# Storing the last chunk's dot products to DRAM from two DMA queues (SP and Activation)

A Trainium2 kernel in raw Bass, reviewed for correctness before it was run.

## The reference

~~~python
import numpy as np
import jax
import jax.numpy as jnp
def _softmax(x, axis=-1):
    return jax.nn.softmax(x, axis=axis)
def _gelu(x):
    return jax.nn.gelu(x, approximate=True)
def _silu(x):
    return jax.nn.silu(x)
def _sigmoid(x):
    return jax.nn.sigmoid(x)
def _layernorm(x, axis=-1, eps=1e-05):
    m = jnp.mean(x, axis=axis, keepdims=True)
    v = jnp.var(x, axis=axis, keepdims=True)
    return (x - m) / jnp.sqrt(v + eps)
def _scatter_add(tgt, idx, src, axis=0):
    return tgt.at[idx].add(src)
def _segment_sum(src, seg, n):
    return jax.ops.segment_sum(src, seg, n)
kernel_name = 'mk_dlrm_tower_d1_rec_r8_2b71e3'
def setup_inputs(seed: int=0):
    np.random.seed(seed)
    _w = jnp.asarray
    def _rec_inputs():
        import jax
        import jax.numpy as jnp
        _tk = jax.random.key(seed)
        ids = jnp.stack([jax.random.randint(jax.random.fold_in(_tk, 200 + f), (2048,), 0, v, jnp.int32) for f, v in enumerate([1000, 1000, 125000, 1250, 1000, 12500, 12500, 12500, 1000, 1000, 1000, 12500, 1000, 1250, 12500, 12500, 1000, 1250, 12500, 1000, 12500, 1000, 12500, 1250, 1000, 1000])], axis=1)
        tbl_0 = 0.05 * jax.random.normal(jax.random.fold_in(_tk, 500 + 0), (1000, 128), jnp.float32)
        tbl_1 = 0.05 * jax.random.normal(jax.random.fold_in(_tk, 500 + 1), (1000, 128), jnp.float32)
        tbl_2 = 0.05 * jax.random.normal(jax.random.fold_in(_tk, 500 + 2), (125000, 128), jnp.float32)
        tbl_3 = 0.05 * jax.random.normal(jax.random.fold_in(_tk, 500 + 3), (1250, 128), jnp.float32)
        tbl_4 = 0.05 * jax.random.normal(jax.random.fold_in(_tk, 500 + 4), (1000, 128), jnp.float32)
        tbl_5 = 0.05 * jax.random.normal(jax.random.fold_in(_tk, 500 + 5), (12500, 128), jnp.float32)
        tbl_6 = 0.05 * jax.random.normal(jax.random.fold_in(_tk, 500 + 6), (12500, 128), jnp.float32)
        tbl_7 = 0.05 * jax.random.normal(jax.random.fold_in(_tk, 500 + 7), (12500, 128), jnp.float32)
        tbl_8 = 0.05 * jax.random.normal(jax.random.fold_in(_tk, 500 + 8), (1000, 128), jnp.float32)
        tbl_9 = 0.05 * jax.random.normal(jax.random.fold_in(_tk, 500 + 9), (1000, 128), jnp.float32)
        tbl_10 = 0.05 * jax.random.normal(jax.random.fold_in(_tk, 500 + 10), (1000, 128), jnp.float32)
        tbl_11 = 0.05 * jax.random.normal(jax.random.fold_in(_tk, 500 + 11), (12500, 128), jnp.float32)
        tbl_12 = 0.05 * jax.random.normal(jax.random.fold_in(_tk, 500 + 12), (1000, 128), jnp.float32)
        tbl_13 = 0.05 * jax.random.normal(jax.random.fold_in(_tk, 500 + 13), (1250, 128), jnp.float32)
        tbl_14 = 0.05 * jax.random.normal(jax.random.fold_in(_tk, 500 + 14), (12500, 128), jnp.float32)
        tbl_15 = 0.05 * jax.random.normal(jax.random.fold_in(_tk, 500 + 15), (12500, 128), jnp.float32)
        tbl_16 = 0.05 * jax.random.normal(jax.random.fold_in(_tk, 500 + 16), (1000, 128), jnp.float32)
        tbl_17 = 0.05 * jax.random.normal(jax.random.fold_in(_tk, 500 + 17), (1250, 128), jnp.float32)
        tbl_18 = 0.05 * jax.random.normal(jax.random.fold_in(_tk, 500 + 18), (12500, 128), jnp.float32)
        tbl_19 = 0.05 * jax.random.normal(jax.random.fold_in(_tk, 500 + 19), (1000, 128), jnp.float32)
        tbl_20 = 0.05 * jax.random.normal(jax.random.fold_in(_tk, 500 + 20), (12500, 128), jnp.float32)
        tbl_21 = 0.05 * jax.random.normal(jax.random.fold_in(_tk, 500 + 21), (1000, 128), jnp.float32)
        tbl_22 = 0.05 * jax.random.normal(jax.random.fold_in(_tk, 500 + 22), (12500, 128), jnp.float32)
        tbl_23 = 0.05 * jax.random.normal(jax.random.fold_in(_tk, 500 + 23), (1250, 128), jnp.float32)
        tbl_24 = 0.05 * jax.random.normal(jax.random.fold_in(_tk, 500 + 24), (1000, 128), jnp.float32)
        tbl_25 = 0.05 * jax.random.normal(jax.random.fold_in(_tk, 500 + 25), (1000, 128), jnp.float32)
        _rk = jax.random.fold_in(_tk, 7)
        r_dense_features = -0.000520686 + 1.00062 * jax.random.normal(jax.random.fold_in(_rk, 101), (2048, 128), jnp.float32)
        W_top1 = 0.0405887 * jax.random.normal(jax.random.fold_in(_tk, 801), (607, 512), jnp.float32)
        W_top2 = 0.0441942 * jax.random.normal(jax.random.fold_in(_tk, 802), (512, 256), jnp.float32)
        W_top3 = 0.0625 * jax.random.normal(jax.random.fold_in(_tk, 803), (256, 1), jnp.float32)
        b_top1 = jnp.zeros((512,), jnp.float32)
        b_top2 = jnp.zeros((256,), jnp.float32)
        return (r_dense_features, ids, tbl_0, tbl_1, tbl_2, tbl_3, tbl_4, tbl_5, tbl_6, tbl_7, tbl_8, tbl_9, tbl_10, tbl_11, tbl_12, tbl_13, tbl_14, tbl_15, tbl_16, tbl_17, tbl_18, tbl_19, tbl_20, tbl_21, tbl_22, tbl_23, tbl_24, tbl_25, W_top1, b_top1, W_top2, b_top2, W_top3)
    r_dense_features, ids, tbl_0, tbl_1, tbl_2, tbl_3, tbl_4, tbl_5, tbl_6, tbl_7, tbl_8, tbl_9, tbl_10, tbl_11, tbl_12, tbl_13, tbl_14, tbl_15, tbl_16, tbl_17, tbl_18, tbl_19, tbl_20, tbl_21, tbl_22, tbl_23, tbl_24, tbl_25, W_top1, b_top1, W_top2, b_top2, W_top3 = _rec_inputs()
    def _L0_rec_setup():
        import jax, jax.numpy as jnp
        import numpy as np
        B, F, D = (2048, 26, 128)
        key = jax.random.key(seed)
        k1, k2 = jax.random.split(key)
        dense_features = jax.random.normal(k1, (B, D), dtype=jnp.float32)
        sparse_values = jax.random.normal(k2, (B, F, D), dtype=jnp.float32)
        return {'dense_features': dense_features, 'sparse_values': sparse_values}
    _L0_rec_all = _L0_rec_setup()
    _L0_rec_in = {k: v for k, v in _L0_rec_all.items() if k in ()}
    del _L0_rec_all
    return {'r_dense_features': r_dense_features, 'ids': ids, 'tbl_0': tbl_0, 'tbl_1': tbl_1, 'tbl_2': tbl_2, 'tbl_3': tbl_3, 'tbl_4': tbl_4, 'tbl_5': tbl_5, 'tbl_6': tbl_6, 'tbl_7': tbl_7, 'tbl_8': tbl_8, 'tbl_9': tbl_9, 'tbl_10': tbl_10, 'tbl_11': tbl_11, 'tbl_12': tbl_12, 'tbl_13': tbl_13, 'tbl_14': tbl_14, 'tbl_15': tbl_15, 'tbl_16': tbl_16, 'tbl_17': tbl_17, 'tbl_18': tbl_18, 'tbl_19': tbl_19, 'tbl_20': tbl_20, 'tbl_21': tbl_21, 'tbl_22': tbl_22, 'tbl_23': tbl_23, 'tbl_24': tbl_24, 'tbl_25': tbl_25, 'W_top1': W_top1, 'b_top1': b_top1, 'W_top2': W_top2, 'b_top2': b_top2, 'W_top3': W_top3}
def reference(r_dense_features, ids, tbl_0, tbl_1, tbl_2, tbl_3, tbl_4, tbl_5, tbl_6, tbl_7, tbl_8, tbl_9, tbl_10, tbl_11, tbl_12, tbl_13, tbl_14, tbl_15, tbl_16, tbl_17, tbl_18, tbl_19, tbl_20, tbl_21, tbl_22, tbl_23, tbl_24, tbl_25, W_top1, b_top1, W_top2, b_top2, W_top3):
    import jax
    import jax.numpy as jnp
    def _L0_rec_ref(dense_features, sparse_values):
        import jax, jax.numpy as jnp
        import numpy as np
        B, F, D = (2048, 26, 128)
        sd = jnp.einsum('bfd,bd->bf', sparse_values, dense_features)
        ss = jnp.einsum('bfd,bgd->bfg', sparse_values, sparse_values)
        iu, ju = jnp.triu_indices(F, k=1)
        pairs = ss[:, iu, ju]
        return jnp.concatenate([dense_features, sd, pairs], axis=1)
    e = jnp.stack([tbl_0[ids[:, 0]], tbl_1[ids[:, 1]], tbl_2[ids[:, 2]], tbl_3[ids[:, 3]], tbl_4[ids[:, 4]], tbl_5[ids[:, 5]], tbl_6[ids[:, 6]], tbl_7[ids[:, 7]], tbl_8[ids[:, 8]], tbl_9[ids[:, 9]], tbl_10[ids[:, 10]], tbl_11[ids[:, 11]], tbl_12[ids[:, 12]], tbl_13[ids[:, 13]], tbl_14[ids[:, 14]], tbl_15[ids[:, 15]], tbl_16[ids[:, 16]], tbl_17[ids[:, 17]], tbl_18[ids[:, 18]], tbl_19[ids[:, 19]], tbl_20[ids[:, 20]], tbl_21[ids[:, 21]], tbl_22[ids[:, 22]], tbl_23[ids[:, 23]], tbl_24[ids[:, 24]], tbl_25[ids[:, 25]]], axis=1)
    z = _L0_rec_ref(r_dense_features, e)
    z = z.reshape(z.shape[0], -1)
    h = jnp.concatenate([z, r_dense_features], axis=1)
    h = jnp.maximum(h @ W_top1 + b_top1, 0.0)
    h = jnp.maximum(h @ W_top2 + b_top2, 0.0)
    y = h @ W_top3
    return y
_drawn_inputs = setup_inputs
def setup_inputs(seed=0):
    import zlib
    import numpy as np
    out = dict(_drawn_inputs(seed))
    spreads = {'b_top1': (0.0, 0.1), 'b_top2': (0.0, 0.1)}
    factors = {}
    for name, (base, spread) in spreads.items():
        noise = np.random.default_rng([zlib.crc32(name.encode()), seed]).standard_normal(out[name].shape)
        drawn = base * np.exp(spread * noise) if base else spread * noise
        out[name] = jnp.asarray(drawn.astype(out[name].dtype))
    for name, factor in factors.items():
        out[name] = (out[name] * factor).astype(out[name].dtype)
    return out
~~~

## The kernel before

This version passed the check below.

~~~python
import concourse.bass as bass
from concourse import mybir
from concourse.alu_op_type import AluOpType as ALU
from contextlib import ExitStack
import itertools
B, F, D = 2048, 26, 128
ROWS = [1000, 1000, 125000, 1250, 1000, 12500, 12500, 12500, 1000, 1000, 1000, 12500, 1000,
        1250, 12500, 12500, 1000, 1250, 12500, 1000, 12500, 1000, 12500, 1250, 1000, 1000]
N1, N2 = 512, 256
P = 128
NF = F + 1
SMALL = min(ROWS)
LOOKUPS = (12, 11, 11, 11)
NO = min(LOOKUPS)
ONEHOT = [f for f in range(F) if ROWS[f] == SMALL][:max(LOOKUPS)]
GATHERED = [f for f in range(F) if f not in ONEHOT]
CH = 256
TILES = CH // P
NCH = B // CH
BOTH = 2 * CH
NPAIR = NCH // 2
Q = 4
NI = NF
QS = CH // Q
PACK = 2
TILE = P // (Q // PACK)
ALONE = len(GATHERED) // 2
UNITS = 2 * ALONE + 1
UNIT = [GATHERED[2 * u:2 * u + 2] for u in range(ALONE)]
ODD = ONEHOT[NO]
RING = 6
RPP = 8
TP = SMALL // RPP
PARTS = 4
PROWS = RPP // PARTS
PLACES = 3
IDSLOTS = 6
RAWS = 8
GPU = 8
GUNITS = QS // GPU
NJ = NF - 1
PAIRS = NF * (NF - 1) // 2
DIST = NF // 2
ZC = -(-PAIRS // P)
ZR = PAIRS // ZC
ZI = ZR // DIST
LAYER2 = 4
EXTRA = LOOKUPS[0] + 2
HALF = RPP * D // 2
WARM = 24
FIRST = ("i0 a0 b0 i1 s1 l0 c0 i2 s2 l1 c1 i3 s3 r0 l2 c2 i4 s4 r1 l3 c3 i5 s5 r2 l4 c4 s6 i6 r3 l5 c5 s7 i7 r4 "
         "l6 c6 s8 i8 r5 l7 c7 s9 i9 r6 f l8 c8 s10 i10 l9 c9 s11 i11 r8 l10 c10 r9 j0 l11 c11 e0 e1 e2 e3 r10 j1 "
         "e4 e5 g j2 e6 e7 r11 j3 j4 j5")
SECOND = ("l0 q12 l1 q13 l2 q14 d0 d1 d2 d3 d4 d5 d6 c0 d7 c1 c2 r0 o0 o1 o2 r1 o3 r2 o4 "
          "r3 i6 l3 c3 r4 i7 l4 c4 r5 i8 l5 c5 i9 l6 c6 r6 i10 l7 c7 r7 f l8 c8 r8 l9 c9 r9 l10 c10 r10 "
          "j0 m0 g m1 e0 e1 r11 e2 e3 e4 e5 e6 e7 r12 m2 j1 m3 r13 j2 j3 m4 r14 j4 j5")
LEAD = "l0 l1 r0 o0 o1 r1 d0 d1 d2 d3 d4 d5 d6 c0 d7 c1 r2 o2 r3 o3 o4 r4 "
THIRD = (LEAD + "l2 c2 l3 c3 r5 i6 l4 c4 r6 i7 l5 c5 i8 r7 f l6 c6 i9 l7 c7 r8 i10 l8 c8 r9 l9 c9 l10 c10 r10 "
         "j0 m0 g m1 r11 e0 e1 e2 e3 r12 e4 e5 e6 e7 r13 m2 j1 m3 r14 j2 j3 m4 j4 j5")
LAST = (LEAD + "l2 c2 l3 c3 r5 i6 l4 c4 r6 i7 l5 c5 i8 r7 f l6 c6 i9 l7 c7 r8 i10 l8 c8 r9 l9 c9 r10 g l10 c10 r11 "
        "m0 m1 r12 e0 e1 e2 e3 r13 e4 e5 e6 e7 r14")
TAIL = "k2 k3 k4 d0 d1 d2 d3 d4 d5 d6 d7 o0 o1 o2 o3 o4 m0 m1 m2 m3 m4"
ORDER = [FIRST, SECOND, THIRD, LAST, TAIL]
WEIGHT_DMAS = ZC + 6
DMA = 16
def steps(order):
    return [(step[0], int(step[1:] or 0)) for step in order.split()]
def looked(j):
    return sum(LOOKUPS[:j])
def unit_no(j, u):
    return UNITS * j - (j > 0) + u - (j == 0 and u > ALONE)
def pair(row):
    i, d = divmod(row, DIST)
    if i == NF - 1:
        return NJ - DIST + d, NF - 1
    i, j = divmod(i * (NJ + 1) + d + 1, NJ)
    return min(i, j), max(i, j)
assert sorted(pair(row) for row in range(PAIRS)) == [(a, b) for a in range(NF) for b in range(a + 1, NF)]
Z_DMAS = ZC + 2
def dlrm_tower(nc, dense_t, dense_f, idx, ids_t, tables, w1, b1, w2, b2, w3, y):
    fp32, fp32r, i32, i16 = mybir.dt.float32, mybir.dt.float32r, mybir.dt.int32, mybir.dt.int16
    ACT = mybir.ActivationFunctionType
    dots_dram = nc.dram_tensor("dots_scratch", (2, NI * (NJ + 1), CH), fp32, kind="Internal").ap()
    ctx = ExitStack()
    with ctx:
        def sb(name, shape, dt):
            return ctx.enter_context(nc.sbuf_tensor(name, shape, dt))
        def ps(name, shape, dt):
            return ctx.enter_context(nc.psum_tensor(name, shape, dt))
        def sem(name):
            return ctx.enter_context(nc.semaphore(name))
        feat = sb("feat", [P, 2, CH, NF], fp32)
        table_hi = sb("table_hi", [P, NO + 1, RPP * D], fp32r)
        table_lo = sb("table_lo", [P, NO + 1, RPP * D], fp32r)
        onehot = sb("onehot", [P, PLACES, PROWS, BOTH], fp32r)
        ids_bc = sb("ids_bc", [P, IDSLOTS, BOTH], i16)
        rows = sb("rows", [P, RING, 2, TILES, D], fp32)
        dense_sb = sb("dense_sb", [P, CH], fp32)
        idx_sb = sb("idx_sb", [P, 2, UNITS * 2 * TILES], i32)
        dots = sb("dots", [P, PACK * NJ * QS], fp32)
        zt = sb("zt", [P, ZC + 1, CH], fp32)
        w1_sb = sb("w1_sb", [P, ZC + 1, N1], fp32)
        w2_sb = sb("w2_sb", [P, N1 // P, N2], fp32)
        w3_sb = sb("w3_sb", [P, N2], fp32)
        b1_sb = sb("b1_sb", [P, N1 // P], fp32)
        b2_sb = sb("b2_sb", [P, N2], fp32)
        h1 = sb("h1", [P, N1 // P, CH], fp32)
        h2 = sb("h2", [P, TILES, N2], fp32)
        y_sb = sb("y_sb", [P, B // P], fp32)
        row_i = sb("row_i", [P, 1], i32)
        row_f = sb("row_f", [P, 1], fp32)
        ident = sb("ident", [P, P], fp32)
        diag = h1[:, 2, 0:P].bitcast(i32)
        w1_dense2 = h1[:, 0:2, :].rearrange("p a b -> p (a b)")
        def raw_table(u):
            slot = u % RAWS
            if slot < 3:
                return dots[:, slot * RPP * D:(slot + 1) * RPP * D]
            if slot == 3:
                return zt[:].rearrange("p c b -> p (c b)")
            if slot == 4:
                return h1[:].rearrange("p c b -> p (c b)")
            if slot == 7:
                return w2_sb[:].rearrange("p c n -> p (c n)")
            return w1_sb[:, 2 * (slot - 5):2 * (slot - 4), :].rearrange("p c n -> p (c n)")
        tr_ps = ps("tr_ps", [P, 2, 2, CH], fp32)
        oh_ps = ps("oh_ps", [P, 2, BOTH], fp32)
        dot_ps = ps("dot_ps", [P, 2, 512], fp32)
        mlp_ps = ps("mlp_ps", [P, 2, 512], fp32)
        idx_loaded = [sem(f"idx_loaded{p}") for p in range(2)]
        ids_loaded = [sem(f"ids_loaded{s}") for s in range(IDSLOTS)]
        rows_loaded = [sem(f"rows_loaded{s}") for s in range(RING)]
        dense_loaded = sem("dense_loaded")
        table_loaded = [sem(f"table_loaded{u}") for u in range(NO + 1)]
        dense_out = sem("dense_out")
        weights_loaded = sem("weights_loaded")
        iotas_made = sem("iotas_made")
        ids_shifted = sem("ids_shifted")
        row_f_made = sem("row_f_made")
        ident_made = sem("ident_made")
        warmed = sem("warmed")
        half_loaded = sem("half_loaded")
        half_hi_made = sem("half_hi_made")
        half_lo_made = sem("half_lo_made")
        hi_made = sem("hi_made")
        lo_made = sem("lo_made")
        w1_summed = sem("w1_summed")
        onehot_made = sem("onehot_made")
        onehot_read = sem("onehot_read")
        transposed = sem("transposed")
        transposed_out = sem("transposed_out")
        looked_up_out = sem("looked_up_out")
        dots_done = sem("dots_done")
        dots_out_act = sem("dots_out_act")
        dots_out_dve = sem("dots_out_dve")
        dots_stored = sem("dots_stored")
        z_loaded = [sem(f"z_loaded{p}") for p in range(2)]
        l1_done = sem("l1_done")
        h1_made = sem("h1_made")
        l2_done = sem("l2_done")
        h2_made = sem("h2_made")
        y_made = sem("y_made")
        y_stored = sem("y_stored")
        def onehot_part(m, part):
            return onehot[0:TP, (PARTS * m + part) % PLACES]
        def lookup_out(m):
            if m == EXTRA:
                return mlp_ps[:, 0, :]
            return oh_ps[:, (m - (m > EXTRA)) % 2, :]
        def feat_view(par, fs):
            v = feat[:, par].rearrange("p b f -> p f b")
            return v[:, fs[0] + 1:fs[-1] + 2:max(fs[-1] - fs[0], 1)]
        def unit_view(u):
            if u == ALONE:
                return feat[:, :, :, ODD + 1]
            return feat_view(int(u > ALONE), UNIT[u % (ALONE + 1)])
        def spare(a, b):
            return feat[:, 0].rearrange("p b f -> p (b f)")[:, a:b]
        def z_of(n):
            if n >= NCH - 2:
                z = n - (NCH - 2)
                return spare(z * (ZC + 1) * CH, (z + 1) * (ZC + 1) * CH).rearrange("p (c b) -> p c b", b=CH)
            return zt[:]
        def dots_of(n):
            if n == NCH - 1:
                return spare(2 * (ZC + 1) * CH, 2 * (ZC + 1) * CH + PACK * NJ * QS)
            return dots[:]
        def dot_rows(t):
            return slice(TILE * t, TILE * t + PACK * NI)
        def dot_copy(n, v, t):
            dst = dots_of(n)[dot_rows(t)].rearrange("p (x g) -> p x g", g=QS)[:, :, v * GPU:(v + 1) * GPU]
            src = dot_ps[dot_rows(t), v % 2, 0:GPU * PACK * NJ].rearrange("p (g x) -> p x g", g=GPU)
            return dst, src
        block = ctx.enter_context(nc.Block())
        @block.sync
        def _(sp):
            def load_idx(j):
                if j >= 2:
                    sp.wait_ge(transposed, unit_no(j - 1, 0))
                sp.dma_start(idx_sb[:, j % 2, :], idx[j]).then_inc(idx_loaded[j % 2], DMA)
            def load_ids(m):
                if m >= IDSLOTS:
                    sp.wait_ge(onehot_made, PARTS * (m - IDSLOTS + 1))
                sp.dma_start(ids_bc[:, m % IDSLOTS, :], ids_t[m]).then_inc(ids_loaded[m % IDSLOTS], DMA)
            def load_dense(n):
                if n:
                    sp.wait_ge(dense_out, n)
                sp.dma_start(dense_sb[:], dense_f[n]).then_inc(dense_loaded, DMA)
            def load_first_table():
                raw = raw_table(0)
                src = tables[ONEHOT[0]].rearrange("(r c) d -> r (c d)", c=RPP)
                for half in range(2):
                    cs = slice(half * HALF, (half + 1) * HALF)
                    loaded = table_loaded[0] if half else half_loaded
                    sp.dma_start(raw[0:120, cs], src[0:120, cs]).then_inc(loaded, DMA)
                    sp.dma_start(raw[120:TP, cs], src[120:TP, cs]).then_inc(loaded, DMA)
            def load_table(u):
                raw = raw_table(u)
                src = tables[ONEHOT[u]].rearrange("(r c) d -> r (c d)", c=RPP)
                if u >= RAWS:
                    sp.wait_ge(lo_made, u - RAWS + 1)
                if u == 4:
                    sp.wait_ge(ident_made, 1)
                sp.dma_start(raw[0:120], src[0:120]).then_inc(table_loaded[u], DMA)
                sp.dma_start(raw[120:TP], src[120:TP]).then_inc(table_loaded[u], DMA)
            def store_products(n):
                sp.wait_ge(dots_out_act, GUNITS * (n + 1))
                sp.wait_ge(dots_out_dve, GUNITS * (n + 1))
                products = dots_dram[n % 2, 0:NI * NJ, :].rearrange("(i j) b -> i j b", j=NJ)
                for q in range(Q):
                    row = TILE * (q // PACK) + NI * (q % PACK)
                    own = dots_of(n)[row:row + NI].rearrange("p (k j g) -> p k j g", k=PACK, j=NJ)
                    sp.dma_start(products[:, :, q * QS:(q + 1) * QS], own[:, q % PACK]).then_inc(dots_stored, DMA)
            def make_z(n):
                z = z_of(n)
                loaded = z_loaded[n % 2]
                if 0 < n < NCH - 2:
                    sp.wait_ge(l1_done, N1 // P * n)
                sp.dma_start(z[:, ZC, :], dense_t[n]).then_inc(loaded, DMA)
                sp.wait_ge(dots_stored, Q * DMA * (n + 1))
                for c in range(ZC):
                    i0, m = c * ZI, min(ZI, NF - 1 - c * ZI)
                    runs = dots_dram[n % 2, i0 * (NJ + 1) + 1:(i0 + m) * (NJ + 1) + 1, :]
                    sp.dma_start(z[0:m * DIST, c, :],
                                 runs.rearrange("(i d) b -> i d b", d=NJ + 1)[:, 0:DIST, :]
                                 ).then_inc(loaded, DMA)
                sp.dma_start(z[ZR - DIST:ZR, ZC - 1, :], dots_dram[n % 2, NI * NJ - DIST:NI * NJ, :]
                             ).then_inc(loaded, DMA)
            load_idx(0)
            load_first_table()
            for u in range(1, IDSLOTS):
                load_ids(u)
                load_table(u)
            for u in range(IDSLOTS, RAWS):
                load_table(u)
            load_dense(0)
            load_idx(1)
            for u in range(RAWS, NO + 1):
                load_table(u)
                load_ids(u - RAWS + IDSLOTS)
            for u in range(NO + 1 - RAWS + IDSLOTS, NO + 1):
                load_ids(u)
            load_dense(1)
            for u in range(3):
                load_ids(looked(1) + u)
            sp.wait_ge(lo_made, RAWS)
            for c in range(ZC):
                sp.dma_start(w1_sb[0:ZR, c, :], w1[D + c * ZR:D + (c + 1) * ZR, :]).then_inc(weights_loaded, DMA)
            sp.dma_start(w1_sb[:, ZC, :], w1[0:D, :]).then_inc(weights_loaded, DMA)
            sp.dma_start(w1_dense2, w1[D + PAIRS:, :]).then_inc(weights_loaded, DMA)
            sp.dma_start(w2_sb[:], w2.rearrange("(c p) n -> p c n", p=P)).then_inc(weights_loaded, DMA)
            sp.dma_start(w3_sb[:], w3.broadcast_to([P, N2])).then_inc(weights_loaded, DMA)
            sp.dma_start(b1_sb[:], b1).then_inc(weights_loaded, DMA)
            sp.dma_start(b2_sb[:], b2.broadcast_to([P, N2])).then_inc(weights_loaded, DMA)
            for j in range(NPAIR):
                n = 2 * j
                if j:
                    store_products(n - 1)
                    for u in range(IDSLOTS, NO - 2):
                        load_ids(looked(j) + u)
                    make_z(n - 1)
                    for u in range(NO - 2, NO):
                        load_ids(looked(j) + u)
                    load_dense(n + 1)
                if j < NPAIR - 1:
                    for u in range(0 if j else 3, IDSLOTS):
                        load_ids(looked(j + 1) + u)
                store_products(n)
                make_z(n)
                if j < NPAIR - 1:
                    load_dense(n + 2)
                if j < NPAIR - 2:
                    load_idx(j + 2)
            store_products(NCH - 1)
            make_z(NCH - 1)
            sp.wait_ge(y_made, TILES * NCH)
            sp.dma_start(y, y_sb[:]).then_inc(y_stored, DMA)
            sp.wait_ge(y_stored, DMA)
        @block.gpsimd
        def _(pool):
            nc.gpsimd.iota(row_i[:], [[1, 1]], base=0, channel_multiplier=-RPP)
            nc.gpsimd.iota(diag, [[1, P]], base=0, channel_multiplier=-1).then_inc(iotas_made, 1)
            for j, u in itertools.product(range(NPAIR), range(UNITS)):
                if j == 0 and u == ALONE:
                    continue
                i = unit_no(j, u)
                if u == 0:
                    pool.wait_ge(idx_loaded[j % 2], DMA * (j // 2 + 1))
                if i >= RING:
                    pool.wait_ge(transposed, i - RING + 1)
                for k in range(2):
                    f = ODD if u == ALONE else UNIT[u % (ALONE + 1)][k]
                    for t in range(TILES):
                        x = (2 * u + k) * TILES + t
                        nc.gpsimd.indirect_dma_start(
                            rows[:, i % RING, k, t, :], None, tables[f],
                            bass.IndirectOffsetOnAxis(ap=idx_sb[:, j % 2, x:x + 1], axis=0),
                        ).then_inc(rows_loaded[i % RING], DMA)
        @block.scalar
        def _(act):
            def split_first_hi(half):
                cs = slice(half * HALF, (half + 1) * HALF)
                act.wait_ge(table_loaded[0] if half else half_loaded, 2 * DMA)
                nc.scalar.activation(table_hi[0:TP, 0, cs], raw_table(0)[0:TP, cs], ACT.Copy
                                     ).then_inc(hi_made if half else half_hi_made, 1)
            def split_hi(u):
                act.wait_ge(table_loaded[u], 2 * DMA)
                nc.scalar.activation(table_hi[0:TP, u, :], raw_table(u)[0:TP], ACT.Copy).then_inc(hi_made, 1)
            def shift_ids(m):
                act.wait_ge(ids_loaded[m % IDSLOTS], DMA * (m // IDSLOTS + 1))
                ids = ids_bc[:, m % IDSLOTS, :]
                nc.scalar.activation(ids, ids, ACT.Identity, bias=row_f[:, 0:1]).then_inc(ids_shifted, 1)
            def dense_to_feat(n):
                act.wait_ge(dense_loaded, DMA * (n + 1))
                nc.scalar.activation(feat_view(n % 2, [-1])[:, 0], dense_sb[:], ACT.Copy).then_inc(dense_out, 1)
            def transposed_to_feat(j, u):
                i = unit_no(j, u)
                act.wait_ge(transposed, i + 1)
                nc.scalar.activation(unit_view(u), tr_ps[:, i % 2], ACT.Copy).then_inc(transposed_out, 1)
            def looked_up_to_feat(j, u):
                m = looked(j) + u
                act.wait_ge(onehot_read, PARTS * (m + 1))
                if j:
                    act.wait_ge(dots_done, 2 * j * GUNITS)
                both = feat[:, :, :, ONEHOT[u] + 1]
                nc.scalar.activation(both, lookup_out(m).rearrange("p (c b) -> p c b", c=2), ACT.Copy
                                     ).then_inc(looked_up_out, 1)
            def dots_to_sbuf(n, v):
                act.wait_ge(dots_done, n * GUNITS + v + 1)
                if v == 0 and 0 < n < NCH - 1:
                    act.wait_ge(dots_stored, Q * DMA * n)
                nc.scalar.activation(*dot_copy(n, v, 0), ACT.Copy).then_inc(dots_out_act, 1)
            def relu1(n, x):
                if n == 0 and x == 0:
                    act.wait_ge(weights_loaded, WEIGHT_DMAS * DMA)
                    act.wait_ge(w1_summed, 1)
                act.wait_ge(l1_done, n * (N1 // P) + x + 1)
                nc.scalar.activation(h1[:, x, :], mlp_ps[:, x % 2, 0:CH], ACT.Relu,
                                     bias=b1_sb[:, x:x + 1]).then_inc(h1_made, 1)
            act.dma_start(ids_bc[:, 0, :], ids_t[0]).then_inc(ids_loaded[0], DMA)
            act.wait_ge(iotas_made, 1)
            nc.scalar.activation(row_f[:], row_i[:], ACT.Copy).then_inc(row_f_made, 1)
            act.wait_ge(row_f_made, 1)
            for j in range(NPAIR + 1):
                n = 2 * j
                for kind, x in steps(ORDER[j]):
                    if kind == "i":
                        shift_ids(looked(j) + x)
                    if kind == "j":
                        shift_ids(looked(j + 1) + x)
                    if kind in "ab":
                        split_first_hi("ab".index(kind))
                    if kind == "s":
                        split_hi(x)
                    if kind == "c":
                        looked_up_to_feat(j, x)
                    if kind == "r":
                        transposed_to_feat(j, x)
                    if kind == "q":
                        transposed_to_feat(j - 1, x)
                    if kind == "f":
                        dense_to_feat(n)
                    if kind == "g":
                        dense_to_feat(n + 1)
                    if kind == "d":
                        dots_to_sbuf(n - 1, x)
                    if kind == "e":
                        dots_to_sbuf(n, x)
                    if kind in "kom" and x < LAYER2:
                        relu1(n - 3 + "kom".index(kind), x)
        @block.vector
        def _(dve):
            dve.wait_ge(iotas_made, 1)
            nc.vector.tensor_scalar(ident[:], diag, 0.0, None, ALU.is_equal).then_inc(ident_made, 1)
            def split_first_lo(half):
                cs = slice(half * HALF, (half + 1) * HALF)
                dve.wait_ge(hi_made if half else half_hi_made, 1)
                nc.vector.tensor_tensor(table_lo[0:TP, 0, cs], raw_table(0)[0:TP, cs],
                                        table_hi[0:TP, 0, cs].bitcast(fp32), ALU.subtract
                                        ).then_inc(lo_made if half else half_lo_made, 1)
            def split_lo(u):
                dve.wait_ge(hi_made, u + 1)
                nc.vector.tensor_tensor(table_lo[0:TP, u, :], raw_table(u)[0:TP],
                                        table_hi[0:TP, u, :].bitcast(fp32), ALU.subtract).then_inc(lo_made, 1)
            def make_part(m, part):
                if part == 0:
                    dve.wait_ge(ids_shifted, m + 1)
                if PARTS * m + part >= PLACES:
                    dve.wait_ge(onehot_read, PARTS * m + part + 1 - PLACES)
                for c in range(PROWS):
                    last = nc.vector.tensor_scalar(onehot_part(m, part)[:, c, :], ids_bc[0:TP, m % IDSLOTS, :],
                                                   float(part * PROWS + c), None, ALU.is_equal)
                last.then_inc(onehot_made, 1)
            def dots_to_sbuf(n):
                for v in range(GUNITS):
                    dve.wait_ge(dots_done, n * GUNITS + v + 1)
                    if v == 0 and 0 < n < NCH - 1:
                        dve.wait_ge(dots_stored, Q * DMA * n)
                    nc.vector.tensor_copy(*dot_copy(n, v, 1)).then_inc(dots_out_dve, 1)
            def layer3(n):
                if n:
                    dve.wait_ge(y_made, n * TILES)
                for t in range(TILES):
                    dve.wait_ge(l2_done, n * TILES + t + 1)
                    nc.vector.tensor_tensor(h2[:, t, :], mlp_ps[:, t, 0:N2], b2_sb[:], ALU.add).then_inc(h2_made, 1)
                for t in range(TILES):
                    dve.wait_ge(h2_made, n * TILES + t + 1)
                    nc.vector.scalar_tensor_tensor(h2[:, t, :], h2[:, t, :], 0.0, w3_sb[:], ALU.max, ALU.mult,
                                                   accum_out=y_sb[:, n * TILES + t:n * TILES + t + 1]
                                                   ).then_inc(y_made, 1)
            make_part(0, 0)
            split_first_lo(0)
            make_part(0, 1)
            split_first_lo(1)
            make_part(0, 2)
            make_part(0, 3)
            for u in range(1, NO + 1):
                split_lo(u)
                for part in range(PARTS):
                    make_part(u, part)
            for j in range(NPAIR):
                n = 2 * j
                lead = PARTS * (3 if j == 1 else 2)
                if j:
                    for i in range(PLACES, lead + PLACES):
                        make_part(looked(j) + i // PARTS, i % PARTS)
                    dots_to_sbuf(n - 1)
                    layer3(n - 2)
                    for i in range(lead + PLACES, NO * PARTS):
                        make_part(looked(j) + i // PARTS, i % PARTS)
                if j < NPAIR - 1:
                    for i in range(PLACES):
                        make_part(looked(j + 1) + i // PARTS, i % PARTS)
                dots_to_sbuf(n)
                if j == 0:
                    dve.wait_ge(weights_loaded, WEIGHT_DMAS * DMA)
                    nc.vector.tensor_tensor(w1_sb[:, ZC, :], w1_sb[:, ZC, :], w1_dense2, ALU.add
                                            ).then_inc(w1_summed, 1)
                elif j < NPAIR - 1:
                    layer3(n - 1)
            dots_to_sbuf(NCH - 1)
            for n in range(NCH - 3, NCH):
                layer3(n)
        @block.tensor
        def _(pe):
            def transposes(j, u):
                i = unit_no(j, u)
                pe.wait_ge(rows_loaded[i % RING], DMA * TILES * 2 * (i // RING + 1))
                if i == 0:
                    pe.wait_ge(ident_made, 1)
                if i >= 2:
                    pe.wait_ge(transposed_out, i - 1)
                for k in range(2):
                    for t in range(TILES):
                        last = nc.tensor.transpose(tr_ps[:, i % 2, k, t * P:(t + 1) * P], rows[:, i % RING, k, t, :],
                                                   ident[:])
                last.then_inc(transposed, 1)
            def lookup(j, u):
                m = looked(j) + u
                if m == 0:
                    pe.wait_ge(half_hi_made, 1)
                    pe.wait_ge(half_lo_made, 1)
                elif j == 0:
                    pe.wait_ge(hi_made, u + 1)
                    pe.wait_ge(lo_made, u + 1)
                if m == EXTRA:
                    pe.wait_ge(warmed, 1)
                elif m >= 2:
                    pe.wait_ge(looked_up_out, m - 1 - (m in (EXTRA + 1, EXTRA + 2)))
                for part in range(PARTS):
                    if m == 0 and part == PARTS // 2:
                        pe.wait_ge(hi_made, 1)
                        pe.wait_ge(lo_made, 1)
                    pe.wait_ge(onehot_made, PARTS * m + part + 1)
                    for table in (table_hi, table_lo):
                        for c in range(PROWS):
                            row = part * PROWS + c
                            last = nc.tensor.matmul(lookup_out(m), table[0:TP, u, row * D:(row + 1) * D],
                                                    onehot_part(m, part)[:, c, :],
                                                    start=(table is table_hi and row == 0),
                                                    stop=(table is table_lo and row == RPP - 1))
                    last.then_inc(onehot_read, 1)
            def dot_products(n, v):
                if v == 0:
                    pe.wait_ge(transposed_out, unit_no(n // 2, UNITS if n % 2 else ALONE + (n > 0)))
                    pe.wait_ge(looked_up_out, looked(n // 2 + 1))
                    pe.wait_ge(dense_out, n + 1)
                if n or v >= 2:
                    pe.wait_ge(dots_out_act, n * GUNITS + v - 1)
                    pe.wait_ge(dots_out_dve, n * GUNITS + v - 1)
                for gi in range(GPU):
                    for t in range(Q // PACK):
                        b0 = Q * (v * GPU + gi) + PACK * t
                        batches = feat[:, n % 2, b0:b0 + PACK, :]
                        last = nc.tensor.matmul(dot_ps[dot_rows(t), v % 2, gi * PACK * NJ:(gi + 1) * PACK * NJ],
                                                batches.rearrange("p q f -> p (q f)"),
                                                batches[:, :, 0:NJ],
                                                start=True, stop=True)
                last.then_inc(dots_done, 1)
            def layer1(n, x):
                if x == 0:
                    pe.wait_ge(z_loaded[n % 2], DMA * Z_DMAS * (n // 2 + 1))
                    if n == 0:
                        pe.wait_ge(weights_loaded, WEIGHT_DMAS * DMA)
                        pe.wait_ge(w1_summed, 1)
                        pe.wait_ge(looked_up_out, EXTRA + 1)
                if x < 2 and n:
                    pe.wait_ge(h2_made, n * TILES - 1 + x)
                if x >= 2:
                    pe.wait_ge(h1_made, n * (N1 // P) + x - 1)
                for c in range(ZC + 1):
                    m = ZR if c < ZC else P
                    last = nc.tensor.matmul(mlp_ps[:, x % 2, 0:CH], w1_sb[0:m, c, x * P:(x + 1) * P],
                                            z_of(n)[0:m, c, :], start=(c == 0), stop=(c == ZC))
                last.then_inc(l1_done, 1)
            def layer2(n):
                for t in range(TILES):
                    for c in range(N1 // P):
                        if t == 0 and c in (0, N1 // P - 1):
                            pe.wait_ge(h1_made, (N1 // P) * (n + 1) - (c == 0))
                        last = nc.tensor.matmul(mlp_ps[:, t, 0:N2], h1[:, c, t * P:(t + 1) * P],
                                                w2_sb[:, c, :], start=(c == 0), stop=(c == N1 // P - 1))
                    last.then_inc(l2_done, 1)
            pe.wait_ge(ident_made, 1)
            for i in range(WARM):
                last = nc.tensor.transpose(mlp_ps[:, i % 2, 0:P], ident[:], ident[:])
            last.then_inc(warmed, 1)
            for j in range(NPAIR + 1):
                n = 2 * j
                for kind, x in steps(ORDER[j]):
                    if kind == "l":
                        lookup(j, x)
                    if kind == "r":
                        transposes(j, x)
                    if kind == "q":
                        transposes(j - 1, x)
                    if kind == "d":
                        dot_products(n - 1, x)
                    if kind == "e":
                        dot_products(n, x)
                    if kind in "kom" and x < LAYER2:
                        layer1(n - 3 + "kom".index(kind), x)
                    if kind in "kom" and x == LAYER2:
                        layer2(n - 3 + "kom".index(kind))
def kernel(**inputs):
    import numpy as np
    import concourse.bacc as bacc
    from concourse.bass_utils import run_bass_kernel_spmd
    nc = bacc.Bacc("TRN2", target_bir_lowering=False, num_devices=1, dynamic_dma_scratch_size=4096)
    ids = np.ascontiguousarray(inputs["ids"])
    dense = np.asarray(inputs["r_dense_features"])
    ids16 = ids.view(np.int16).reshape(B, F, -1)[:, :, 0]
    def grouped(a):
        return a.reshape(Q, QS, -1).transpose(1, 0, 2).reshape(CH, -1)
    def rows_of(n, fs):
        return grouped(ids[n * CH:(n + 1) * CH, fs]).reshape(TILES, P, -1).transpose(1, 2, 0).reshape(P, -1)
    idx = np.stack([np.concatenate([rows_of(n, GATHERED), rows_of(n, [ODD]), rows_of(n + 1, [ODD]),
                                    rows_of(n + 1, GATHERED)], 1) for n in range(0, NCH, 2)])
    looked_up = np.concatenate([np.concatenate([grouped(ids16[n * CH:(n + 1) * CH, ONEHOT[:LOOKUPS[n // 2]]]).T
                                                for n in (2 * j, 2 * j + 1)], 1) for j in range(NPAIR)])
    looked_up = np.repeat(looked_up[:, None], P, 1)
    place = {ab: row for row, ab in enumerate((a, b) for a in range(NF) for b in range(a + 1, NF))}
    order = np.r_[0:D, [D + place[pair(row)] for row in range(PAIRS)], D + PAIRS:2 * D + PAIRS]
    arrays = {
        "dense_t": dense.reshape(NCH, CH, D).transpose(0, 2, 1),
        "dense_f": np.stack([grouped(dense[n * CH:(n + 1) * CH]).T for n in range(NCH)]),
        "idx": idx,
        "ids_t": looked_up,
    }
    for f in range(F):
        arrays[f"tbl_{f}"] = inputs[f"tbl_{f}"]
    arrays["W_top1"], arrays["W_top2"] = np.asarray(inputs["W_top1"])[order], inputs["W_top2"]
    arrays["b_top1"] = np.asarray(inputs["b_top1"]).reshape(-1, P).T
    for name in ("b_top2", "W_top3"):
        arrays[name] = np.asarray(inputs[name]).reshape(1, N2)
    arrays = {name: np.ascontiguousarray(a) for name, a in arrays.items()}
    aps = {name: nc.dram_tensor(name + "_dram", a.shape, mybir.dt.from_np(a.dtype), kind="ExternalInput").ap()
           for name, a in arrays.items()}
    y = nc.dram_tensor("y_dram", (P, B // P), mybir.dt.float32, kind="ExternalOutput").ap()
    dlrm_tower(nc, aps["dense_t"], aps["dense_f"], aps["idx"], aps["ids_t"], [aps[f"tbl_{f}"] for f in range(F)],
               aps["W_top1"], aps["b_top1"], aps["W_top2"], aps["b_top2"], aps["W_top3"], y)
    r = run_bass_kernel_spmd(nc, [{name + "_dram": a for name, a in arrays.items()}], core_ids=[0])
    return r.results[0]["y_dram"].T.reshape(B, 1)
~~~

## The change

The store of the last chunk's products sits on the tail of the kernel, where nothing is left to hide it. The change moves the body of the store into a shared helper, `store_quarter`. For chunk `NCH - 1`, SP issues quarters 0 and 1 while the Activation engine issues quarters 2 and 3, right after its last product copy. All four quarters still count on `dots_stored`, so `make_z(NCH - 1)` waits for the same total and the issue time is split over two sequencers.

~~~diff
--- before.py
+++ after.py
@@ -190,8 +190,13 @@
         def dot_copy(n, v, t):
             dst = dots_of(n)[dot_rows(t)].rearrange("p (x g) -> p x g", g=QS)[:, :, v * GPU:(v + 1) * GPU]
             src = dot_ps[dot_rows(t), v % 2, 0:GPU * PACK * NJ].rearrange("p (g x) -> p x g", g=GPU)
             return dst, src
+        def store_quarter(engine, n, q):
+            products = dots_dram[n % 2, 0:NI * NJ, :].rearrange("(i j) b -> i j b", j=NJ)
+            row = TILE * (q // PACK) + NI * (q % PACK)
+            own = dots_of(n)[row:row + NI].rearrange("p (k j g) -> p k j g", k=PACK, j=NJ)
+            engine.dma_start(products[:, :, q * QS:(q + 1) * QS], own[:, q % PACK]).then_inc(dots_stored, DMA)
         block = ctx.enter_context(nc.Block())
         @block.sync
         def _(sp):
             def load_idx(j):
@@ -225,13 +230,10 @@
                 sp.dma_start(raw[120:TP], src[120:TP]).then_inc(table_loaded[u], DMA)
             def store_products(n):
                 sp.wait_ge(dots_out_act, GUNITS * (n + 1))
                 sp.wait_ge(dots_out_dve, GUNITS * (n + 1))
-                products = dots_dram[n % 2, 0:NI * NJ, :].rearrange("(i j) b -> i j b", j=NJ)
-                for q in range(Q):
-                    row = TILE * (q // PACK) + NI * (q % PACK)
-                    own = dots_of(n)[row:row + NI].rearrange("p (k j g) -> p k j g", k=PACK, j=NJ)
-                    sp.dma_start(products[:, :, q * QS:(q + 1) * QS], own[:, q % PACK]).then_inc(dots_stored, DMA)
+                for q in range(Q if n < NCH - 1 else Q // 2):
+                    store_quarter(sp, n, q)
             def make_z(n):
                 z = z_of(n)
                 loaded = z_loaded[n % 2]
                 if 0 < n < NCH - 2:
@@ -387,8 +389,13 @@
                     if kind == "e":
                         dots_to_sbuf(n, x)
                     if kind in "kom" and x < LAYER2:
                         relu1(n - 3 + "kom".index(kind), x)
+                    if kind == "d" and n == NCH and x == GUNITS - 1:
+                        act.wait_ge(dots_out_act, GUNITS * NCH)
+                        act.wait_ge(dots_out_dve, GUNITS * NCH)
+                        for q in range(Q // 2, Q):
+                            store_quarter(act, NCH - 1, q)
         @block.vector
         def _(dve):
             dve.wait_ge(iotas_made, 1)
             nc.vector.tensor_scalar(ident[:], diag, 0.0, None, ALU.is_equal).then_inc(ident_made, 1)
~~~

## The check

The check is the build for the chip, then a run in the instruction-level simulator with its race detector on. The run must end, and the outputs must be finite and agree with the reference within bounds. The ways it can end:

A. it passes
B. a data race: two accesses to the same memory (SBUF, PSUM or DRAM) that nothing orders, a PSUM bank conflict among them
C. a semaphore race: a wait that different increments can meet, or an increment or clear that is not ordered with a wait and can change what the wait sees
D. deadlock or hang: instructions wait on each other for ever, whether the build finds the cycle, the simulator stops, or the run times out
E. NaN or inf turns up in an output or on the way
F. wrong values: finite, but they differ from the reference by more than the check allows
G. a read of memory that was never written or still holds another tile's data, or an access out of bounds
H. the build refuses the kernel: no space, an operand or instruction that the hardware rules do not allow, or a check of the builder such as low-precision accumulation
I. the chip stops the program with an error

## The review, before the run

Constants: NCH = 8, GUNITS = 8, Q = 4, DMA = 16. Chunk n raises `dots_stored` from 64n to 64(n+1).

**Totals.** SP issues 7·4 + 2 stores and ACT issues 2, which makes 32·16 = 512. `make_z(7)` waits for 64·8 = 512, so that wait needs every increment. Safe.

**Trigger.** `kind == "d" and n == NCH and x == GUNITS - 1` holds once, at `d7` of TAIL, after `dots_to_sbuf(7, 7)`. Safe.

**Source rows.** Quarters 2 and 3 lie in rows 64–117, which DVE copied. ACT waits `dots_out_dve >= 64` and also `dots_out_act >= 64`. `spare(...)` for chunk 7 is disjoint from both z areas. Safe.

**DRAM slot 1.** Chunk 7 overwrites the slot that `make_z(5)` read. Those reads raise `z_loaded[1]`. PE waits on it before `layer1(5, 0)`, and ACT passes `relu1(5, 2)` and `relu1(5, 3)` on `l1_done` before its stores. Ordered.

**Deadlock.** ACT waits for DVE's chunk-7 copies. These need only PE's `d0..d7` and the copies of both engines, and DVE's `layer3(5)` comes later. No cycle.

**Two engines on one semaphore.** `ids_loaded[0]` already takes increments from ACT and SP, so mixing queues is not refused in itself. There, SP's next increment is ordered behind the consumer's wait through `onehot_made`.

**Order of the `dots_stored` increments against its waits.** This is the least trusted place.

- ACT's and DVE's own waits on it end at chunk 6 with value 384. They precede ACT's new stores, by program order and by `dots_out_dve >= 64`.
- SP's wait for 384 in `make_z(5)` precedes the z(5) loads, then `layer1(5)`, then ACT's `relu1(5, ...)`. Ordered.
- SP's wait for 448 in `make_z(6)`, `sp.wait_ge(dots_stored, Q * DMA * (n + 1))`, has to mean that all four chunk-6 stores have landed.

Before the change, SP issued the chunk-7 stores only after passing that wait, so program order protected it. Now ACT adds 2·16 on its own stream.

A chain from SP's 448 wait to ACT's stores is needed. After that wait SP issues the z(6) product loads, which raise `z_loaded[0]`. Its consumer is `layer1(6, 0)`, step `o0` in TAIL. TAIL reads `k2 k3 k4 d0 ... d7 o0 ...`, so `o0` follows `d7` on PE, and ACT's stores come before `relu1(6, 0)`.

The `k` steps belong to chunk 5. `dot_products(7)` waits on `transposed_out`, `looked_up_out`, `dense_out` and the copy counters. `load_dense(7)` was issued before `store_products(6)`. The chunk-7 copies skip `dots_stored`, because `0 < n < NCH - 1` excludes n = 7. No path exists.

The counter may therefore stand at 384 + 48 from three finished chunk-6 quarters, plus 16 from an ACT quarter of chunk 7. That reaches 448 while a chunk-6 quarter is still in flight. `make_z(6)` would then read `dots_dram[0]` before it is fully written.

The Trainium skill's DMA page warns of exactly this: transfers in flight that share one semaphore can satisfy a counted wait before the earlier one has landed. Issuing from different queues gives no completion order either.

Actual timing probably hides it, since eight units of dot products separate chunk 6's stores from ACT's. Values would then be right, but a detector that works on ordering should still report ACT's increments as unordered with SP's 448 wait. An ACT wait for `dots_stored >= Q * DMA * (NCH - 1)` before its two stores, or a separate semaphore for them, would close it.

**Shapes, dtypes, numerics.** The helper keeps the old slices and access patterns, and `dma_start` from ACT is already used. Unchanged.

A 0.13, B 0.08, C 0.75, D 0.01, E 0.005, F 0.01, G 0.005, H 0.005, I 0.005

Forecast: C.

## The result

The version failed with a semaphore race.

~~~text
SemaphoreRace: Activation (I-1633) increments semaphore 148:dots_stored from 464 to 480 and is not ordered after SP (I-282)'s wait for it >= 448, which can be met by SP (I-276) (incremented it to 400), SP (I-277) (incremented it to 416), SP (I-278) (incremented it to 432), SP (I-279) (incremented it to 448) and also by SP (I-277) (incremented it to 416), SP (I-278) (incremented it to 432), SP (I-279) (incremented it to 448) and this update: on hardware the wait may pass after either.
~~~

## The repair

A later version passed the same check. Against the failing version:

~~~diff
--- before.py
+++ after.py
@@ -154,6 +154,7 @@
         dots_out_act = sem("dots_out_act")
         dots_out_dve = sem("dots_out_dve")
         dots_stored = sem("dots_stored")
+        last_stored = sem("last_stored")
         z_loaded = [sem(f"z_loaded{p}") for p in range(2)]
         l1_done = sem("l1_done")
         h1_made = sem("h1_made")
@@ -195,7 +196,8 @@
             products = dots_dram[n % 2, 0:NI * NJ, :].rearrange("(i j) b -> i j b", j=NJ)
             row = TILE * (q // PACK) + NI * (q % PACK)
             own = dots_of(n)[row:row + NI].rearrange("p (k j g) -> p k j g", k=PACK, j=NJ)
-            engine.dma_start(products[:, :, q * QS:(q + 1) * QS], own[:, q % PACK]).then_inc(dots_stored, DMA)
+            engine.dma_start(products[:, :, q * QS:(q + 1) * QS], own[:, q % PACK]
+                             ).then_inc(last_stored if n == NCH - 1 else dots_stored, DMA)
         block = ctx.enter_context(nc.Block())
         @block.sync
         def _(sp):
@@ -239,7 +241,10 @@
                 if 0 < n < NCH - 2:
                     sp.wait_ge(l1_done, N1 // P * n)
                 sp.dma_start(z[:, ZC, :], dense_t[n]).then_inc(loaded, DMA)
-                sp.wait_ge(dots_stored, Q * DMA * (n + 1))
+                if n == NCH - 1:
+                    sp.wait_ge(last_stored, Q * DMA)
+                else:
+                    sp.wait_ge(dots_stored, Q * DMA * (n + 1))
                 for c in range(ZC):
                     i0, m = c * ZI, min(ZI, NF - 1 - c * ZI)
                     runs = dots_dram[n % 2, i0 * (NJ + 1) + 1:(i0 + m) * (NJ + 1) + 1, :]
~~~

## Which parts matter

Each of these was run through the same check:

- only the part of the repair at lines 157 to 157 (from `z_loaded = [sem(f"z_loaded{p}") for p in range(2)]`) of the failing version: failed with a semaphore race, as before
- the repair without its part at lines 198 to 198 (from `engine.dma_start(products[:, :, q * QS:(q + 1) * QS], own[:, q % PACK]`) of the failing version: failed with a semaphore race, as before
- the repair without its part at lines 242 to 242 (from `sp.wait_ge(dots_stored, Q * DMA * (n + 1))`) of the failing version: deadlocked ("DeadlockException: Deadlock detected! / simulate(): machine quiescent with 13 timeline(s) still parked — deadlock: /   core 0 I-1644: parked on SemWait { wait: SyncWait { sync_type: semaphore, id: 152, ant_name: Some("l1_done"), wait_mode: sem_ge_imm, wait_value: Some(29), wait_reg: None }, receive_overhead_ns: 8 }")

## Why

**The fault.** The change lets a second engine raise a counter whose earlier threshold SP may not have passed yet. These are the lines in the Activation block:

`if kind == "d" and n == NCH and x == GUNITS - 1:` … `store_quarter(act, NCH - 1, q)`

The helper ends in `.then_inc(dots_stored, DMA)`, the same semaphore SP uses for every other chunk.

**The arithmetic.** Each chunk adds Q · DMA = 64. Chunk 6 takes `dots_stored` from 384 to 448. The message lists those four increments as SP's I-276 to I-279, reaching 400, 416, 432 and 448. SP's I-282 is the wait for 448, that is `sp.wait_ge(dots_stored, Q * DMA * (n + 1))` in `make_z(6)`.

The wait should mean that all four chunk-6 quarters are in `dots_dram[0]`. The message gives a second way to reach it: I-277, I-278, I-279 and the Activation update, without I-276. That is 384 + 3·16 + 16 = 448 with one chunk-6 quarter still in flight.

**Why nothing forbids it.** Before the change SP itself issued all chunk-7 stores, after I-282 in its own program. The waits added before Activation's two stores are for `dots_out_act` and `dots_out_dve` to reach 64. Those counters depend on chunk-7 dot products and copies, and no such step, nor any earlier step of Activation's program, depends on SP having passed I-282.

The first use of what SP loads after that wait is `layer1(6, 0)`, step `o0` of TAIL, which follows `d7`. In the simulated run Activation's increment went from 464 to 480, so 448 had already been reached. The detector objects to the missing order, not to the order that occurred.

**The repair.** The selector `last_stored if n == NCH - 1 else dots_stored` takes all four chunk-7 increments off the old counter. `dots_stored` then receives 28 stores · 16 = 448 in all, so its wait for 448 needs every one of them.

The matching wait is `sp.wait_ge(last_stored, Q * DMA)`. Four stores from two queues give 64, so that wait also needs all of them. This removes the alternative, and so cures the fault instead of hiding it. The store still runs from two queues.

**What the part runs decide.**
- The declaration of `last_stored` alone still races, because nothing uses it.
- Without the selector the race remains: the Activation increments still land on `dots_stored`.
- Without the changed wait the kernel deadlocks. In code order the holder comes first: SP in `make_z(7)` waits for `dots_stored` ≥ 512, which now stops at 448. SP therefore never issues the chunk-7 product loads. PE's `layer1(7, 0)` lacks `z_loaded[1]`. Activation's `relu1(7, 0)` then parks on `l1_done` ≥ 7·4 + 0 + 1 = 29, the value reported.

So the selector cures the race, and the new wait must go with it.

**Lines not at fault.** Moving the store body into `store_quarter`, SP's shortened range, and Activation's waits on the copy counters all stay unchanged in the passing version.

**Not settled.** The text does not say which quarter I-1633 is, or which store raised the counter to 464. It does not show whether the values in the failing run were right. Making Activation wait for `dots_stored` ≥ 448 before its stores was not run.

## On a chip

It could do harm on a chip: if a chunk-6 quarter landed later than an Activation quarter of chunk 7, SP could load part of `dots_dram[0]` before it was written and `layer1(6, ...)` would then use old products, with no error raised. This rests on the Trainium skill's page "DMA: Bandwidth & Descriptors", which says that a counted wait can pass early when two DMAs in flight share a semaphore, and reports stale reads from this on trn2 in one test program. How often the timing here would allow it is not shown; eight units of chunk-7 copies stand between the chunk-6 copies and Activation's stores.

## The review in hindsight

The forecast was right. The deciding step was to ask which earlier waits on `dots_stored` the new increments could satisfy, and not to stop at the correct total of 512. It searched for "A chain from SP's 448 wait to ACT's stores" and followed PE's order in TAIL. It found that `o0` comes after `d7` and that the chunk-7 copies skip the `dots_stored` wait. Its sum, three chunk-6 quarters plus one Activation quarter reaching 448, is the combination the tool printed.

One statement was left untested: that an Activation wait for `dots_stored >= Q * DMA * (NCH - 1)` "would close it". By value it would, since the count could not pass 448 before all chunk-6 stores had landed. It would not by itself place Activation's increment after SP's wait, which is what the message names, and whether the detector accepts it was not run. The other remedy it offered, a separate semaphore for Activation's two stores, is close to the one that passed, which moves SP's two chunk-7 stores to the new semaphore as well.

## What to carry to other kernels

When a DMA moves to another engine's queue but keeps its semaphore, list every earlier wait on that semaphore. Show for each that the moved increment cannot arrive before the wait has been met by the intended stores. A correct final total does not protect the intermediate thresholds, because program order on the old engine may have been the only thing protecting them. A separate semaphore for the whole last group passed here, with the increments and the wait moved together; moving only the increments deadlocked.
